# A change to a kernel

A Trainium2 kernel in Tile for eight cores. Each change is traced through the code before it is run; then its result is given, and at the end why.

## The inputs

From the reference program:

~~~python
kernel_name = 'mk_adaln_d1_jaxref_r8_2eb056'
~~~

The reference program's inputs, by name, type and shape, before any split over the cores:

~~~text
L0_attn_x: bfloat16 [2, 1024, 128]
L0_attn_W_dq: bfloat16 [128, 32]
L0_attn_W_uq: bfloat16 [32, 128]
L0_attn_W_dkv: bfloat16 [128, 32]
L0_attn_W_uk: bfloat16 [32, 128]
L0_attn_W_uv: bfloat16 [32, 128]
L0_attn_W_o: bfloat16 [128, 128]
L0_ffn_Wr1: bfloat16 [128, 32]
L0_ffn_br1: bfloat16 [32]
L0_ffn_Wr2: bfloat16 [32, 8]
L0_ffn_br2: bfloat16 [8]
L0_ffn_Ws1: bfloat16 [128, 512]
L0_ffn_bs1: bfloat16 [512]
L0_ffn_Ws2: bfloat16 [512, 128]
L0_ffn_bs2: bfloat16 [128]
L0_ffn_We1: bfloat16 [8, 128, 512]
L0_ffn_be1: bfloat16 [8, 512]
L0_ffn_We2: bfloat16 [8, 512, 128]
L0_ffn_be2: bfloat16 [8, 128]
L0_c: bfloat16 [2, 128]
L0_wmod: bfloat16 [128, 768]
~~~

## The kernel

This version passes the check below.

~~~python
import concourse.bass as bass
from concourse import mybir
import ml_dtypes
import numpy as np
F32 = mybir.dt.float32
BF16 = mybir.dt.bfloat16
ALU = mybir.AluOpType
ACTF = mybir.ActivationFunctionType
AX = mybir.AxisListType
ENG = mybir.EngineType
RG = [list(range(8))]
NEG = -1.0e30
S_LEN = 1024
NT = 8
NWARM = 0
T2 = 128
ORDER = [3, 7, 6, 5, 4, 2, 1, 0]
PIECES = [[3, 5, 6, 7], [0, 1, 2, 4]]
def runs(tiles):
    r = []
    for j, t in enumerate(tiles):
        if r and r[-1][1] + r[-1][2] == t:
            r[-1][2] += 1
        else:
            r.append([j, t, 1])
    return r
def input_shard_spec():
    cols = (None, ("core_b", "hbm"))
    return {
        "L0_attn_x": ("core_a", None, None),
        "L0_c": ("core_a", None),
        "L0_attn_W_uq": cols,
        "L0_attn_W_uk": cols,
        "L0_attn_W_uv": cols,
    }
def bc(ap, shape):
    return ap.to_broadcast(shape)
def kernel(tc, ins, outs):
    nc = tc.nc
    out = outs[0][:]
    ins = {k: v[:] for k, v in ins.items()}
    pe, act, dve, pool = nc.tensor, nc.scalar, nc.vector, nc.gpsimd
    import contextlib
    with contextlib.ExitStack() as ctx:
        ctx.enter_context(tc.manual_schedule(engines={ENG.Activation, ENG.PE, ENG.DVE, ENG.SP}))
        sb = ctx.enter_context(tc.sbuf_pool(name="sb", bufs=1))
        wk = ctx.enter_context(tc.sbuf_pool(name="wk", bufs=2))
        ps_mx = ctx.enter_context(tc.psum_pool(name="ps_mx", bufs=2))
        ps_ex = ctx.enter_context(tc.psum_pool(name="ps_ex", bufs=4))
        def bank(shape, dt, name):
            return ps_ex.tile(shape, dt, name=name, tag="ex")
        x = ins["L0_attn_x"]
        xs = sb.tile([128, NT, 128], BF16, name="xs")
        xr = x[0].rearrange("(t p) c -> p t c", p=128)
        crow = sb.tile([1, 128], BF16, name="crow")
        wmod = sb.tile([128, 6, 128], BF16, name="wmod")
        wmr = ins["L0_wmod"].rearrange("k (s d) -> k s d", s=6)
        wd = sb.tile([128, 64], BF16, name="wd")
        wu = sb.tile([32, 96], BF16, name="wu")
        for i, n in enumerate(("uq", "uk", "uv")):
            nc.gpsimd.dma_start(out=wu[:, 32 * i:32 * i + 32], in_=ins["L0_attn_W_" + n])
        nc.sync.dma_start(out=crow[:], in_=ins["L0_c"])
        nc.sync.dma_start(out=xs[:, 0:4, :], in_=xr[:, 0:4, :])
        nc.sync.dma_start(out=wd[:, 0:32], in_=ins["L0_attn_W_dq"])
        nc.sync.dma_start(out=wd[:, 32:64], in_=ins["L0_attn_W_dkv"])
        nc.sync.dma_start(out=wmod[:, 0:2, :], in_=wmr[:, 0:2, :])
        nc.sync.dma_start(out=xs[:, 4:8, :], in_=xr[:, 4:8, :])
        ftab = np.zeros((8, 128, 6), dtype=np.float32)
        for r in range(8):
            ftab[r, :, r // 4] = 1.0
            ftab[r, :, 2 + r % 4] = 1.0
        fd = nc.inline_tensor(ftab, name="c_flags")
        eye = np.eye(128, dtype=np.float32)
        mq = np.where(np.tril(np.ones((128, 128))) > 0, 0.0, NEG).astype(np.float32)
        cd = nc.inline_tensor(np.concatenate([eye, mq, mq.T], axis=1).astype(ml_dtypes.bfloat16), name="c_masks")
        masks = sb.tile([128, 3, 128], BF16, name="masks")
        nc.scalar.dma_start(out=masks[:], in_=cd[:].rearrange("p (a b) -> p a b", a=3))
        identb = masks[:, 0, :]
        maskq = masks[:, 1, :]
        maskt = masks[:, 2, :]
        identf = sb.tile([128, 128], F32, name="identf")
        wmask = sb.tile([128, 896], BF16, name="wmask")
        pool.memset(wmask[:, 0:384], 0.0)
        pool.memset(wmask[:, 512:896], 0.0)
        pool.tensor_copy(wmask[:, 384:512], maskq)
        wmaskt = sb.tile([128, 896], BF16, name="wmaskt")
        pool.memset(wmaskt[:, 0:384], 0.0)
        pool.memset(wmaskt[:, 512:896], 0.0)
        pool.tensor_copy(wmaskt[:, 384:512], maskt)
        cent = sb.tile([128, 128], F32, name="cent")
        wz = sb.tile([128, 512], BF16, name="wz")
        dve.memset(wz[:], 0.0)
        dm = ps_mx.tile([128, 2, 512], F32, name="dm", tag="mx")
        qps = ps_mx.tile([128, 2, 512], F32, name="qps", tag="mx")
        def warm(n):
            for _ in range(n):
                pe.matmul(dm[:, 0, :], lhsT=wz[:, 0:128], rhs=wz[:], start=True, stop=True)
        warm(4)
        act.preload_act_table(ACTF.Exp)
        ones1 = sb.tile([1, 1], BF16, name="ones1")
        dve.memset(ones1[:], 1.0)
        mhalf = sb.tile([128, NT], F32, name="mhalf")
        pool.memset(mhalf[:], -0.5)
        econst = sb.tile([128, 8], F32, name="econst")
        pool.memset(econst[:], 2.718281828459045)
        Qc = sb.tile([128, NT, 4, 32], BF16, name="Qc")
        Kc = sb.tile([128, NT, 4, 32], BF16, name="Kc")
        Vt = sb.tile([128, NT, 4, 32], BF16, name="Vt")
        dve.memset(Qc[:, :, :, 24:32], 0.0)
        dve.memset(Kc[:, :, :, 25:32], 0.0)
        dve.memset(Kc[:, :, :, 24:25], 1.0)
        pool.memset(Vt[:, :, :, 9:32], 0.0)
        pool.memset(Vt[:, :, :, 8:9], 1.0)
        cps = bank([128, 512], F32, "cps")
        pe.matmul(cps[:, 0:1], lhsT=crow[:], rhs=ones1[:], start=True, stop=True)
        warm(2)
        th = sb.tile([128, 1], F32, name="th")
        act.activation(th[:], cps[:, 0:1], ACTF.Tanh, scale=0.5)
        scu = sb.tile([128, 1], F32, name="scu")
        dve.scalar_tensor_tensor(scu[:], th[:], 1.0, cps[:, 0:1], ALU.add, ALU.mult)
        sc = sb.tile([128, 1], F32, name="sc")
        dve.tensor_scalar(sc[:], scu[:], 0.5, None, ALU.mult)
        sch = sb.tile([128, 2], BF16, name="sch")
        dve.tensor_scalar(sch[:, 0:1], scu[:], 0.5, None, ALU.mult)
        dve.tensor_tensor(sch[:, 1:2], sc[:], sch[:, 0:1], ALU.subtract)
        xT = sb.tile([128, S_LEN], BF16, name="xT")
        qkv = sb.tile([128, NT, 96], F32, name="qkv")
        st = sb.tile([128, NT, 6], F32, name="st")
        rstd = [sb.tile([128, 4], F32, name=f"rstd{i}") for i in range(2)]
        dd = [sb.tile([128, 4], F32, name=f"dd{i}") for i in range(2)]
        d2 = [sb.tile([128, 4], F32, name=f"d2{i}") for i in range(2)]
        s2 = [sb.tile([128, 4], F32, name=f"s2{i}") for i in range(2)]
        ve = [sb.tile([128, 4], F32, name=f"ve{i}") for i in range(2)]
        KQT = sb.tile([128, 2, S_LEN], BF16, name="KQT")
        KT = KQT[:, 0, :]
        QT = KQT[:, 1, :]
        KTs = sb.tile([128, S_LEN], BF16, name="KTs")
        QTm = sb.tile([128, S_LEN], BF16, name="QTm")
        def stats_a(ts):
            for t in ts:
                dve.bn_stats(st[:, t, :], xs[:, t, :])
        def stats_b(hf):
            stats_c(hf)
            stats_d(hf)
        def stats_c(hf):
            hs = slice(4 * hf, 4 * hf + 4)
            dve.tensor_tensor(dd[hf][:], st[:, hs, 1], st[:, hs, 4], ALU.subtract)
            dve.scalar_tensor_tensor(s2[hf][:], st[:, hs, 2], 128e-5, st[:, hs, 5], ALU.add, ALU.add)
        def stats_d(hf):
            dve.scalar_tensor_tensor(d2[hf][:], dd[hf][:], 0.25, dd[hf][:], ALU.mult, ALU.mult)
            dve.scalar_tensor_tensor(ve[hf][:], s2[hf][:], 1.0 / 128, d2[hf][:], ALU.mult, ALU.add)
            pool.tensor_tensor(rstd[hf][:], ve[hf][:], mhalf[:, 0:4], ALU.pow)
        def xtrans(hf):
            cs = slice(512 * hf, 512 * hf + 512)
            xps = bank([128, 4, 128], BF16, "xps")
            for j in range(4):
                pe.transpose(xps[:, j, :], xs[:, 4 * hf + j, :], identb)
            act.copy(xT[:, cs], xps[:].rearrange("p a b -> p (a b)"))
        dve.tensor_scalar(cent[:], identb, -1.0 / 128, None, ALU.add)
        stats_a(range(0, 4))
        stats_b(0)
        wps = bank([32, 256], BF16, "wps")
        pe.transpose(wps[:, 0:128], wd[:, 0:32], identb)
        pe.transpose(wps[:, 128:256], wd[:, 32:64], identb)
        wdt = sb.tile([32, 256], BF16, name="wdt")
        act.copy(wdt[:], wps[:])
        mps = bank([128, 512], F32, "mps")
        for i, seg in enumerate((1, 0)):
            pe.matmul(mps[:, i:i + 1], lhsT=wmod[:, seg, :], rhs=sch[:, 0:1], start=True, stop=False)
            pe.matmul(mps[:, i:i + 1], lhsT=wmod[:, seg, :], rhs=sch[:, 1:2], start=False, stop=True)
        ca1 = sb.tile([128, 1], F32, name="ca1")
        act.activation(ca1[:], mps[:, 0:1], ACTF.Copy, bias=1.0)
        sa1 = sb.tile([128, 1], F32, name="sa1")
        act.copy(sa1[:], mps[:, 1:2])
        weff_ps = bank([128, 512], F32, "weff_ps")
        pe.matmul(weff_ps[:, 0:32], lhsT=wdt[:, 0:128], rhs=wu[:, 0:32], start=True, stop=True)
        pe.matmul(weff_ps[:, 32:96], lhsT=wdt[:, 128:256], rhs=wu[:, 32:96], start=True, stop=True)
        wp = sb.tile([128, 96], F32, name="wp")
        xtrans(0)
        dve.tensor_scalar(wp[:], weff_ps[:, 0:96], ca1[:], None, ALU.mult)
        weff = sb.tile([128, 96], F32, name="weff")
        w2ps = bank([128, 512], F32, "w2ps")
        pe.matmul(w2ps[:, 0:96], lhsT=cent[:], rhs=wp[:], start=True, stop=True)
        wh = sb.tile([128, 96], BF16, name="wh")
        wl = sb.tile([128, 96], BF16, name="wl")
        act.copy(wh[:], w2ps[:, 0:96])
        act.copy(weff[:], weff_ps[:, 0:96])
        stats_a(range(4, 6))
        dve.tensor_tensor(wl[:], w2ps[:, 0:96], wh[:], ALU.subtract)
        stats_a(range(6, 8))
        xtrans(1)
        cst = sb.tile([128, 96], F32, name="cst")
        q4 = [qps[:, hf, :].rearrange("p (a b) -> p a b", a=4) for hf in range(2)]
        def qkv_mm(hf):
            for j in range(4):
                t = 4 * hf + j
                pe.matmul(q4[hf][:, j, 0:96], lhsT=xT[:, 128 * t:128 * t + 128], rhs=wh[:], start=True, stop=False)
                pe.matmul(q4[hf][:, j, 0:96], lhsT=xT[:, 128 * t:128 * t + 128], rhs=wl[:], start=False, stop=True)
        def qkv_ev(hf, c):
            hs = slice(4 * hf, 4 * hf + 4)
            w = c.stop - c.start
            dve.tensor_tensor(qkv[:, hs, c], q4[hf][:, :, c], bc(rstd[hf][:].unsqueeze(2), [128, 4, w]), ALU.mult)
        qf = [sb.tile([128, 4, 32], F32, name=f"qf{hf}") for hf in range(2)]
        def heads(ap):
            return ap.rearrange("p t (h d) -> p t h d", h=4)
        def k_split(hf):
            hs = slice(4 * hf, 4 * hf + 4)
            kin = heads(qkv[:, hs, 32:64])
            dve.tensor_copy(Kc[:, hs, :, 0:8], kin)
            act.copy(Kc[:, hs, :, 16:24], kin)
            dve.tensor_tensor(Kc[:, hs, :, 8:16], kin, Kc[:, hs, :, 0:8], ALU.subtract)
        def q_split(hf, eng):
            hs = slice(4 * hf, 4 * hf + 4)
            qin = heads(qf[hf][:])
            eng.tensor_tensor(qf[hf][:], qkv[:, hs, 0:32], bc(cst[:, 0:32].unsqueeze(1), [128, 4, 32]), ALU.add)
            eng.tensor_copy(Qc[:, hs, :, 0:8], qin)
            act.copy(Qc[:, hs, :, 8:16], qin)
            eng.tensor_tensor(Qc[:, hs, :, 16:24], qin, Qc[:, hs, :, 0:8], ALU.subtract)
        def act_ev(hf, c):
            for j in range(4):
                act.activation(qkv[:, 4 * hf + j, c], q4[hf][:, j, c], ACTF.Copy, scale=rstd[hf][:, j:j + 1])
        def split_v(hf):
            hs = slice(4 * hf, 4 * hf + 4)
            vf = sb.tile([128, 4, 32], F32, name=f"vf{hf}")
            pool.tensor_tensor(vf[:], qkv[:, hs, 64:96], bc(cst[:, 64:96].unsqueeze(1), [128, 4, 32]), ALU.add)
            pool.tensor_copy(Vt[:, hs, :, 0:8], heads(vf[:]))
        def ktrans(hf, i):
            cs = slice(512 * hf, 512 * hf + 512)
            src = (Kc, Qc)[i]
            tps = bank([128, 512], BF16, "ktps")
            for j in range(4):
                pe.transpose(tps[:, 128 * j:128 * j + 128],
                             src[:, 4 * hf + j, :, :].rearrange("p h d -> p (h d)"), identb)
            if i == 0:
                act.copy(KQT[:, i, cs], tps[:])
                for p in range(2):
                    nc.sync.dma_start(out=KTs[64 * p:64 * p + 64, cs], in_=KQT[64 - 64 * p:128 - 64 * p, 0, cs])
            elif hf:
                act.copy(KQT[:, i, cs], tps[:])
            else:
                dve.tensor_copy(KQT[:, i, cs], tps[:])
        CQ, CK, CV = slice(0, 32), slice(32, 64), slice(64, 96)
        qkv_mm(0)
        cops = bank([128, 512], F32, "cops")
        pe.matmul(cops[:, 0:96], lhsT=bc(sa1[:], [128, 128]), rhs=weff[:], start=True, stop=True)
        act.copy(cst[:], cops[:, 0:96])
        stats_c(1)
        qkv_ev(0, CK)
        qkv_ev(0, CQ)
        qkv_mm(1)
        k_split(0)
        stats_d(1)
        q_split(0, dve)
        warm(2)
        ktrans(0, 0)
        ktrans(0, 1)
        act_ev(1, slice(0, 96))
        q_split(1, pool)
        dve.tensor_copy(identf[:], identb)
        w1 = sb.tile([128, 9, 512], BF16, name="w1")
        w2 = sb.tile([128, 9, 4, 128], BF16, name="w2")
        nc.sync.dma_start(out=wmod[:, 2:6, :], in_=wmr[:, 2:6, :])
        wo = sb.tile([128, 128], BF16, name="wo")
        nc.sync.dma_start(out=wo[:], in_=ins["L0_attn_W_o"])
        pid = nc.sync.partition_id()
        flags = sb.tile([128, 6], F32, name="flags")
        nc.sync.dma_start(out=flags[:], in_=fd[bass.ds(pid, 1), :, :].rearrange("o p f -> (o p) f"))
        b1 = sb.tile([128, 128], BF16, name="b1")
        b2 = sb.tile([9, 128], BF16, name="b2")
        wr1 = sb.tile([128, 32], BF16, name="wr1")
        wr2 = sb.tile([33, 8], BF16, name="wr2")
        br1r = sb.tile([1, 32], BF16, name="br1r")
        FI = sb.tile([128, 6, 128], BF16, name="FI")
        dve.memset(b1[64:96, :], 0.0)
        r1s = [sb.tile([33, T2], BF16, name=f"r1_{i}") for i in range(2)]
        Gs = [sb.tile([T2, 9], BF16, name=f"G_{i}") for i in range(2)]
        for i in range(2):
            pool.memset(r1s[i][32:33, :], 1.0)
            pool.memset(Gs[i][:, 8:9], 1.0)
        iota8 = sb.tile([128, 8], F32, name="iota8")
        pool.iota(iota8[:], pattern=[[1, 8]], base=0, channel_multiplier=0,
                  allow_small_or_imprecise_dtypes=True)
        sbT = sb.tile([128, 1], F32, name="sbT")
        cbT = sb.tile([128, 1], F32, name="cbT")
        gs = sb.tile([128, 2, 128], F32, name="gs")
        gab = sb.tile([128, 2, 128], F32, name="gab")
        wob = sb.tile([128, 128], BF16, name="wob")
        br1 = sb.tile([32, 1], F32, name="br1")
        gbt = gab[:, 1, :]
        rgb = sb.tile([128, 128], F32, name="rgb")
        def clampg(dst, src, nm, shape):
            hi = wk.tile(shape, F32, name="hi" + nm, tag="ghi")
            lo = wk.tile(shape, F32, name="lo" + nm, tag="glo")
            sg = wk.tile(shape, F32, name="sg" + nm, tag="gsg")
            pool.tensor_scalar(hi[:], src, 0.25, None, ALU.max)
            pool.tensor_scalar(lo[:], src, -0.25, None, ALU.min)
            pool.tensor_scalar(sg[:], src, 0.0, None, ALU.is_ge)
            pool.tensor_tensor(hi[:], hi[:], lo[:], ALU.subtract)
            pool.tensor_tensor(hi[:], hi[:], sg[:], ALU.mult)
            pool.tensor_tensor(dst, hi[:], lo[:], ALU.add)
        def mod():
            gaps = bank([128, 512], F32, "gaps")
            for i, seg in enumerate((2, 5)):
                o = slice(128 * i, 128 * i + 128)
                for k in range(2):
                    pe.matmul(gaps[:, o], lhsT=bc(sch[:, k:k + 1], [128, 128]), rhs=wmod[:, seg, :],
                              start=(k == 0), stop=(k == 1))
            for i, seg in enumerate((3, 4)):
                for k in range(2):
                    pe.matmul(gaps[:, 256 + i:257 + i], lhsT=wmod[:, seg, :], rhs=sch[:, k:k + 1],
                              start=(k == 0), stop=(k == 1))
            pe.matmul(gaps[0:32, 260:261], lhsT=br1r[:], rhs=ones1[:], start=True, stop=True)
            act.copy(gs[:].rearrange("p b c -> p (b c)"), gaps[:, 0:256])
            act.copy(sbT[:], gaps[:, 256:257])
            act.activation(cbT[:], gaps[:, 257:258], ACTF.Copy, bias=1.0)
            act.copy(br1[:], gaps[0:32, 260:261])
            clampg(gab[:], gs[:], "a", [128, 2, 128])
            pool.tensor_tensor(wob[:], gab[:, 0, :], wo[:], ALU.mult)
        pm = sb.tile([128, NT, 2, 4], F32, name="pm")
        def chunks(qt):
            n = 128 * (qt + 1)
            return [(0, n)] if n <= 512 else [(0, 512), (512, n)]
        class MUnit:
            def __init__(self, qt, p, a, b):
                self.qt, self.p, self.a, self.b = qt, p, a, b
                self.last = b == 128 * (qt + 1)
            def masks(self):
                self.mx = ps_mx.tile([128, 2, 512], F32, name="mx", tag="mx")
                n = self.b - self.a
                w = 512
                pe.matmul(self.mx[:, 0, 0:w], lhsT=identb, rhs=wmask[:, 512 - n:512 - n + w] if self.last else wz[:],
                          start=True, stop=False, skip_group_check=True)
                if self.last:
                    for j in (1,):
                        pe.matmul(self.mx[:, j, self.b - 128 - self.a:self.b - self.a], lhsT=identb, rhs=maskq,
                                  start=True, stop=False, skip_group_check=True)
            def scores(self):
                qt, a, b, mx = self.qt, self.a, self.b, self.mx
                h0 = 2 * self.p
                for j in range(2):
                    hp = slice(32 * (h0 + j), 32 * (h0 + j) + 32)
                    pe.matmul(mx[:, j, 0:b - a], lhsT=QT[hp, 128 * qt:128 * qt + 128], rhs=KT[hp, a:b],
                              start=not self.last and j > 0, stop=True, skip_group_check=True,
                              tile_position=(32 * (h0 + j), 0))
                if a == 0 and self.last:
                    dve.tensor_reduce(Qc[:, qt, h0:h0 + 2, 24:25], mx[:, :, 0:b], AX.X, ALU.max, negate=True)
                else:
                    dve.tensor_reduce(pm[:, qt, a // 512, h0:h0 + 2], mx[:, :, 0:b - a], AX.X, ALU.max)
                    if a:
                        dve.tensor_reduce(Qc[:, qt, h0:h0 + 2, 24:25],
                                          pm[:, qt, :, h0:h0 + 2].rearrange("p s h -> p h s"), AX.X, ALU.max,
                                          negate=True)
        def fin(qt, p):
            q0 = 128 * qt
            rows = slice(64 - 64 * p, 128 - 64 * p)
            tps = bank([128, 512], F32, "ftps")
            pe.matmul(tps[rows, 0:128], lhsT=Qc[:, qt, 2 * p:2 * p + 2, :].rearrange("p h d -> p (h d)"), rhs=identb,
                      start=True, stop=True, tile_position=(0, 64 - 64 * p))
            act.copy(QTm[rows, q0:q0 + 128], tps[rows, 0:128])
        pts = {}
        tail = [False]
        class EUnit:
            def __init__(self, qt, p, a, b):
                self.qt, self.p, self.a, self.b = qt, p, a, b
                self.ks = list(range(a // 128, b // 128))
                self.last = b == 128 * (qt + 1)
            def masks(self):
                used = self.b - self.a
                if tail[0] and self.qt != 1:
                    self.ex2 = ps_mx.tile([128, 2, 512], F32, name="ex2", tag="mx")
                    self.exs = [self.ex2[:, 0, :], self.ex2[:, 1, :]]
                else:
                    self.ex2 = None
                    self.exs = [bank([128, 512], F32, "ex") for _ in range(2)]
                n = used if tail[0] else 512
                pe.matmul(self.exs[0][:, 0:n], lhsT=identb,
                          rhs=wmaskt[:, 512 - used:512 - used + n] if self.last else wz[:, 0:n],
                          start=True, stop=False, skip_group_check=True)
                if self.last:
                    for j in (1,):
                        pe.matmul(self.exs[j][:, used - 128:used], lhsT=identb, rhs=maskt, start=True,
                                  stop=False, skip_group_check=True)
            def scores(self):
                q0 = 128 * self.qt
                h0 = 2 * self.p
                for i, k in enumerate(self.ks):
                    for j in range(2):
                        g = (h0 + j + 2) % 4
                        hs_ = slice(32 * g, 32 * g + 32)
                        pe.matmul(self.exs[j][:, 128 * i:128 * i + 128], lhsT=KTs[hs_, 128 * k:128 * k + 128],
                                  rhs=QTm[hs_, q0:q0 + 128], start=(i == 0 and not self.last and j > 0), stop=True,
                                  skip_group_check=True, tile_position=(32 * g, 0))
            def exps(self):
                used = self.b - self.a
                h0 = 2 * self.p
                if self.ex2 is not None:
                    pt2 = wk.tile([128, 2, 512], BF16, name="pt2", tag="pt2", bufs=6)
                    act.activation(pt2[:, :, 0:used], self.ex2[:, :, 0:used], ACTF.Exp, scale=float(8 ** -0.5))
                    for j in range(2):
                        for i, k in enumerate(self.ks):
                            pts[self.qt, h0 + j, k] = pt2[:, j, 128 * i:128 * i + 128]
                    return
                for j in range(2):
                    pt = wk.tile([128, 512], BF16, name="pt", tag="pt", bufs=28)
                    act.activation(pt[:, 0:used], self.exs[j][:, 0:used], ACTF.Exp, scale=float(8 ** -0.5))
                    for i, k in enumerate(self.ks):
                        pts[self.qt, h0 + j, k] = pt[:, 128 * i:128 * i + 128]
        def piece_of(qt):
            for pi, tl in enumerate(PIECES):
                if qt in tl:
                    return pi, tl.index(qt)
        accs = {}
        snds = {}
        def fill(d, n):
            for _ in range(n):
                pe.matmul(d[:], lhsT=wz[:, 0:128], rhs=wz[:], start=True, stop=True)
        def pv(qt):
            abank = bank([128, 512], F32, "accT")
            accT = abank[:, 0:128]
            for k in range(qt + 1):
                for h in range(4):
                    pe.matmul(accT[32 * h:32 * h + 32, :], lhsT=Vt[:, k, h, :], rhs=pts[qt, h, k],
                              start=(k == 0), stop=(k == qt), skip_group_check=True, tile_position=(0, 32 * h))
            accs[qt] = wk.tile([128, 128], F32, name="accs", tag="accs", bufs=3)
            if tail[0]:
                dve.tensor_copy(accs[qt][:], accT)
            else:
                act.copy(accs[qt][:], accT)
        def norm(qt):
            pi, j = piece_of(qt)
            if pi not in snds:
                snds[pi] = sb.tile([128, 8, 4, 8], BF16, name=f"snd{pi}")
            nbank = bank([128, 512], F32, "nrm")
            nrm = nbank[:, 0:36]
            selr = identf[:].rearrange("p (h d) -> p h d", h=4)[:, :, 0:9]
            pe.matmul(nrm, lhsT=accs[qt][:], rhs=selr, start=True, stop=True)
            nv = nrm.rearrange("p (h d) -> p h d", h=4)
            rc = wk.tile([128, 4], F32, name="rc", tag="rc")
            dve.reciprocal(rc[:], nv[:, :, 8])
            dve.tensor_tensor(snds[pi][:, j:8:4, :, :], bc(nv[:, :, 0:8].unsqueeze(1), [128, 2, 4, 8]),
                              bc(rc[:].unsqueeze(1).unsqueeze(3), [128, 2, 4, 8]), ALU.mult)
        def norm_first(nt):
            if 1 not in snds:
                snds[1] = sb.tile([128, 8, 4, 8], BF16, name="snd1")
            nbank = bank([128, 512], F32, "nrm")
            selr = identf[:].rearrange("p (h d) -> p h d", h=4)[:, :, 0:9]
            for j in range(nt):
                pe.matmul(nbank[:, 36 * j:36 * j + 36], lhsT=accs[PIECES[1][j]][:], rhs=selr, start=True, stop=True,
                          skip_group_check=True)
            nv = nbank[:, 0:36 * nt].rearrange("p (t h d) -> p t h d", t=nt, h=4)
            rc = wk.tile([128, nt, 4], F32, name="rcf", tag="rcf")
            dve.reciprocal(rc[:], nv[:, :, :, 8])
            for g in range(2):
                dve.tensor_tensor(snds[1][:, 4 * g:4 * g + nt, :, :], nv[:, :, :, 0:8],
                                  bc(rc[:].unsqueeze(3), [128, nt, 4, 8]), ALU.mult)
        rcvs = {}
        def send(pi):
            rcv = sb.tile([128, 8, 32], BF16, name=f"rcv{pi}")
            with tc.collective(replica_groups=RG, shared_outs=[rcv[:]], sems=1) as cc:
                n = cc.remote_dma_broadcast_einops(rcv[:], snds[pi][:].rearrange("p s h d -> p s (h d)"),
                                                   remote_sem=cc.sems[0], rearrange="R p S f -> S p R f")
                cc.wait_inc(cc.sems[0], n, acquire=[rcv[:]])
            rcvs[pi] = rcv
        class Piece:
            pass
        def post_stages(pi):
            P = Piece()
            P.pi = pi
            def s0():
                atp = bank([128, T2], F32, "atp")
                for g in range(2):
                    pe.matmul(atp[:], lhsT=rcvs[pi][:, 4 * g:4 * g + 4, :].rearrange("p r f -> p (r f)"),
                              rhs=FI[:, g, :], start=(g == 0), stop=(g == 1))
                att_t = wk.tile([128, T2], BF16, name="att_t", tag="att_t")
                dve.tensor_copy(att_t[:], atp[:])
                P.att_t = att_t
            def s1():
                yps = bank([T2, 128], F32, "yps")
                for j, t in enumerate(PIECES[pi]):
                    pe.matmul(yps[:], lhsT=FI[:, 2 + j, :], rhs=xs[:, t, :], start=(j == 0), stop=False)
                pe.matmul(yps[:], lhsT=P.att_t[:], rhs=wob[:], start=False, stop=True)
                st2 = wk.tile([T2, 6], F32, name="st2", tag="st2")
                dve.bn_stats(st2[:], yps[:])
                mv = wk.tile([T2, 2], F32, name="mv", tag="mv")
                dve.bn_aggr(mv[:], st2[:])
                ve2 = wk.tile([T2, 1], F32, name="ve2", tag="ve2")
                dve.tensor_scalar(ve2[:], mv[:, 1:2], 1e-5, None, ALU.add)
                P.x1 = sb.tile([T2, 128], F32, name=f"x1_{pi}")
                act.copy(P.x1[:], yps[:])
                rs2 = wk.tile([T2, 1], F32, name="rs2", tag="rs2")
                pool.tensor_tensor(rs2[:], ve2[:], mhalf[0:T2, 0:1], ALU.pow)
                P.yps, P.mv, P.rs2 = yps, mv, rs2
            def s1b():
                yps, mv, rs2 = P.yps, P.mv, P.rs2
                xn = wk.tile([T2, 128], F32, name="xn", tag="xn")
                P.xg = sb.tile([T2, 128], F32, name=f"xg_{pi}")
                pool.tensor_tensor(P.xg[:], P.x1[:], rgb[:], ALU.mult)
                dve.tensor_scalar(xn[:], yps[:], mv[:, 0:1], rs2[:], ALU.subtract, ALU.mult)
                P.xn = xn
            def s2():
                htp = bank([128, T2], F32, "htp")
                pe.transpose(htp[:], P.xn[:], identf[0:T2, 0:T2])
                P.hT = wk.tile([128, T2], BF16, name="hT", tag="hT")
                dve.tensor_scalar(P.hT[:], htp[:], cbT[:], sbT[:], ALU.mult, ALU.add)
            def r0():
                rps = bank([32, T2], F32, "rps")
                pe.matmul(rps[:], lhsT=wr1[:], rhs=P.hT[:], start=True, stop=True)
                dve.tensor_scalar(r1s[pi][0:32, :], rps[:], br1[:], 0.0, ALU.add, ALU.max)
            def r1_():
                lps = bank([T2, 8], F32, "lps")
                pe.matmul(lps[:], lhsT=r1s[pi][:], rhs=wr2[:], start=True, stop=True)
                g8 = wk.tile([T2, 8], F32, name="g8", tag="g8")
                i8 = wk.tile([T2, 8], mybir.dt.uint32, name="i8", tag="i8")
                lg = wk.tile([T2, 8], F32, name="lg", tag="lg")
                dve.tensor_copy(lg[:], lps[:])
                dve.max_with_indices(g8[:], i8[:], lg[:])
                nb = wk.tile([T2, 1], F32, name="nb", tag="nb")
                dve.tensor_scalar(nb[:], g8[:, 0:1], -0.5, None, ALU.mult)
                P.t8 = wk.tile([T2, 8], F32, name="t8", tag="t8")
                act.activation(P.t8[:], g8[:], ACTF.Tanh, bias=nb[:], scale=0.5)
                i8f = wk.tile([T2, 2], F32, name="i8f", tag="i8f")
                dve.tensor_copy(i8f[:], i8[:, 0:2])
                oh = wk.tile([T2, 2, 8], F32, name="oh", tag="oh")
                for k in range(2):
                    dve.tensor_scalar(oh[:, k, :], iota8[0:T2, :], i8f[:, k:k + 1], 0.5, ALU.is_equal, ALU.mult)
                P.op = wk.tile([T2, 8], F32, name="op", tag="op")
                P.om = wk.tile([T2, 8], F32, name="om", tag="om")
                dve.tensor_tensor(P.op[:], oh[:, 0, :], oh[:, 1, :], ALU.add)
                dve.tensor_tensor(P.om[:], oh[:, 1, :], oh[:, 0, :], ALU.subtract)
            def r2():
                den = wk.tile([T2, 8], F32, name="den", tag="den")
                dve.tensor_scalar(den[:], P.t8[:], -1.0, 1.0, ALU.mult, ALU.add)
                rden = wk.tile([T2, 8], F32, name="rden", tag="rden")
                dve.reciprocal(rden[:], den[:])
                ge = wk.tile([T2, 8], F32, name="ge", tag="ge")
                dve.scalar_tensor_tensor(ge[:], P.t8[:], 1.0, rden[:], ALU.add, ALU.mult)
                gz = wk.tile([T2, 1], F32, name="gz", tag="gz")
                dve.reduce_sum(gz[:], ge[:], AX.X)
                gr = wk.tile([T2, 1], F32, name="gr", tag="gr")
                dve.reciprocal(gr[:], gz[:])
                gd = wk.tile([T2, 1], F32, name="gd", tag="gd")
                dve.scalar_tensor_tensor(gd[:], ge[:, 1:2], ge[:, 0:1], gr[:], ALU.subtract, ALU.mult)
                P.tw = wk.tile([T2, 1], F32, name="tw", tag="tw")
                act.activation(P.tw[:], gd[:], ACTF.Tanh, scale=0.25)
            def r3():
                P.wgt = wk.tile([T2, 8], F32, name="wgt", tag="wgt")
                dve.scalar_tensor_tensor(P.wgt[:], P.om[:], P.tw[:], P.op[:], ALU.mult, ALU.add)
                dve.tensor_copy(Gs[pi][:, 0:8], P.wgt[:])
            def r4():
                gtp = bank([9, T2], BF16, "gtp")
                pe.transpose(gtp[:], Gs[pi][:], identb[0:T2, 0:T2])
                P.GT = wk.tile([9, T2], BF16, name="GT", tag="GT")
                dve.tensor_copy(P.GT[:], gtp[:])
            return P, [s0, s1, s1b, s2, r0, r1_, r2, r3, r4]
        order = [0, 1, 2, 3, 4, 5, 6, 7, 8]
        def ffn_stages(P):
            pairs = [order[g:g + 2] for g in range(0, 9, 2)]
            hold = {}
            oph = {}
            hpss = {}
            def upb(gi):
                es = pairs[gi]
                hps = ps_mx.tile([128, 2, 512], F32, name="hps", tag="mx")
                for i, e in enumerate(es):
                    g, r = (2, 64) if e == 8 else (i, 32 * i + 4 * e)
                    gp = slice(32 * g, 32 * g + 32)
                    pe.matmul(hps[:, i, :].rearrange("p (j t) -> p j t", j=4), lhsT=b1[gp, :],
                              rhs=bc(identb[gp, r:r + 4].unsqueeze(2), [32, 4, T2]), start=True, stop=False,
                              skip_group_check=True, tile_position=(32 * g, 0))
                hpss[gi] = hps
            def up(gi):
                es = pairs[gi]
                if gi not in hpss:
                    upb(gi)
                hps = hpss[gi]
                for i, e in enumerate(es):
                    for j in range(4):
                        pe.matmul(hps[:, i, j * T2:j * T2 + T2], lhsT=w1[:, e, 128 * j:128 * j + 128], rhs=P.hT[:],
                                  start=False, stop=True, skip_group_check=True)
                a = wk.tile([128, 2, 512], BF16, name="aT", tag="aT", bufs=3)
                act.activation(a[:, 0:len(es), 0:4 * T2], hps[:, 0:len(es), 0:4 * T2], ACTF.Silu)
                hold[gi] = a
            def down(gi):
                es = pairs[gi]
                a = hold[gi]
                ops = bank([T2, 2, 128], F32, "ops")
                for i, e in enumerate(es):
                    for j in range(4):
                        pe.matmul(ops[:, i, :], lhsT=a[:, i, j * T2:j * T2 + T2], rhs=w2[:, e, j, :],
                                  start=(j == 0), stop=(j == 3 and e != 8))
                    if e == 8:
                        pe.matmul(ops[:, i, :], lhsT=P.GT[:], rhs=b2[:], start=False, stop=True)
                oph[gi] = ops
            def accum(gi):
                es = pairs[gi]
                ops = oph[gi]
                if gi == 0:
                    P.acc = sb.tile([T2, 128], F32, name=f"facc{P.pi}")
                for i, e in enumerate(es):
                    if e == 0:
                        dve.scalar_tensor_tensor(P.acc[:], ops[:, i, :], P.wgt[:, e:e + 1], P.xg[:], ALU.mult,
                                                 ALU.add)
                    elif e == 8:
                        P.osh = ops[:, i, :]
                    else:
                        dve.scalar_tensor_tensor(P.acc[:], ops[:, i, :], P.wgt[:, e:e + 1], P.acc[:], ALU.mult,
                                                 ALU.add)
            def done():
                pi = P.pi
                dve.tensor_tensor(P.acc[:], P.osh, P.acc[:], ALU.add)
                o = sb.tile([T2, 128], BF16, name=f"o{pi}")
                dve.tensor_tensor(o[:], P.acc[:], gbt, ALU.mult)
                og = sb.tile([T2, 8, 128], BF16, name=f"og{pi}")
                with tc.collective(replica_groups=RG, shared_outs=[og[:]], sems=1) as cc:
                    n = cc.remote_dma_broadcast_einops(og[:], o[:], remote_sem=cc.sems[0], repeat="R p f -> S p R f")
                    cc.wait_inc(cc.sems[0], n, acquire=[og[:]])
                for j, t0, n in runs(PIECES[pi]):
                    for b in range(2):
                        nc.sync.dma_start(
                            out=out[b, 128 * t0:128 * t0 + 128 * n, :].rearrange("(r p) c -> p r c", p=128),
                            in_=og[:, 4 * b + j:4 * b + j + n, :])
            return ([lambda gi=gi: up(gi) for gi in range(5)], [lambda gi=gi: down(gi) for gi in range(5)],
                    [lambda gi=gi: accum(gi) for gi in range(5)], [lambda gi=gi: upb(gi) for gi in range(5)], done)
        mlist = []
        for qt in ORDER:
            us = [MUnit(qt, p, a, b) for p in range(2) for a, b in chunks(qt)]
            mlist.extend([[u] for u in us] if qt > 1 else [us])
        ready, fins, todo = [], [], []
        left = {qt: 2 * len(chunks(qt)) for qt in ORDER}
        done_q = []
        cur = [0]
        PA, sA = post_stages(0)
        PB, sB = post_stages(1)
        def norm_q(qt):
            norm(qt)
            done_q.append(qt)
            for pi, tl in enumerate(PIECES):
                if qt in tl and all(t in done_q for t in tl):
                    send(pi)
        def flush_fins(i):
            while fins and fins[0][0] <= i:
                _, qt, p = fins.pop(0)
                fin(qt, p)
                ready.extend(EUnit(qt, p, a, b) for a, b in chunks(qt))
        def slot(i, mus):
            cur[0] = i
            if not mus:
                tail[0] = True
                flush_fins(i)
            eus = [ready.pop(0)] if ready else []
            if eus and ready and eus[0].qt <= 1 and tail[0]:
                eus.append(ready.pop(0))
            for mu in mus:
                mu.masks()
            for eu in eus:
                eu.masks()
            for mu in mus:
                mu.scores()
            for eu in eus:
                eu.scores()
            flush_fins(i - 2)
            for mu in mus:
                if mu.last:
                    fins.append((i, mu.qt, mu.p))
            for eu in eus:
                eu.exps()
            due = [f for d, f in todo if d <= i]
            todo[:] = [(d, f) for d, f in todo if d > i]
            for f in due:
                f()
            for qt in {eu.qt: 0 for eu in eus}:
                left[qt] -= sum(eu.qt == qt for eu in eus)
                if left[qt] == 0:
                    todo.append((i + 1, lambda qt=qt: pv(qt)))
                    todo.append((i + 2, lambda qt=qt: norm_q(qt)))
        def load_weights():
            nc.sync.dma_start(out=b1[0:32, :], in_=ins["L0_ffn_be1"].rearrange("e (j i) -> (e j) i", i=128))
            nc.sync.dma_start(out=b1[32:64, :], in_=ins["L0_ffn_be1"].rearrange("e (j i) -> (e j) i", i=128))
            nc.sync.dma_start(out=b1[64:68, :], in_=ins["L0_ffn_bs1"].rearrange("(j i) -> j i", i=128))
            nc.sync.dma_start(out=b2[0:8, :], in_=ins["L0_ffn_be2"])
            nc.sync.dma_start(out=b2[8:9, :], in_=ins["L0_ffn_bs2"].unsqueeze(0))
            nc.sync.dma_start(out=wr1[:], in_=ins["L0_ffn_Wr1"])
            nc.sync.dma_start(out=wr2[0:32, :], in_=ins["L0_ffn_Wr2"])
            nc.sync.dma_start(out=wr2[32:33, :], in_=ins["L0_ffn_br2"].unsqueeze(0))
            nc.sync.dma_start(out=br1r[:], in_=ins["L0_ffn_br1"].unsqueeze(0))
            nc.sync.dma_start(out=w1[:, 8, :], in_=ins["L0_ffn_Ws1"])
            nc.sync.dma_start(out=w2[:, 8, :, :], in_=ins["L0_ffn_Ws2"].rearrange("(j p) c -> p j c", p=128))
            for e0 in (0, 4):
                nc.sync.dma_start(out=w1[:, e0:e0 + 4, :], in_=ins["L0_ffn_We1"][e0:e0 + 4].rearrange("e c i -> c e i"))
                for e in range(e0, e0 + 4):
                    nc.sync.dma_start(out=w2[:, e, :, :],
                                      in_=ins["L0_ffn_We2"][e].rearrange("(j p) c -> p j c", p=128))
        def half_a():
            k_split(1)
        def half_b():
            ktrans(1, 1)
            ktrans(1, 0)
            act_ev(0, CV)
            split_v(0)
            split_v(1)
            for i in range(6):
                pool.tensor_scalar(FI[:, i, :], identb, flags[:, i:i + 1], None, ALU.mult)
            load_weights()
        for i, mu in enumerate(mlist):
            slot(i, mu)
            if i == 0:
                half_a()
            if i == 1:
                fin(*fins.pop(0)[1:])
                ready.extend(EUnit(3, 0, a, b) for a, b in chunks(3))
                dmx = bank([128, 512], F32, "dmx")
                for _ in range(4):
                    pe.matmul(dmx[:], lhsT=wz[:, 0:128], rhs=wz[:], start=True, stop=True)
                half_b()
            if i == 12:
                mod()
            if i == 16:
                dve.reciprocal(rgb[:], gbt)
        tail[0] = True
        late = [f for f in fins if f[1] <= 1]
        fins[:] = [f for f in fins if f[1] > 1]
        assert len(late) == 4
        flush_fins(len(mlist))
        def eu_all(eu):
            eu.masks()
            eu.scores()
            eu.exps()
        el = {qt: [e for e in ready if e.qt == qt] for qt in ORDER}
        uA, dA, cA, bA, finA = ffn_stages(PA)
        uB, dB, cB, bB, finB = ffn_stages(PB)
        a0, a1, a1b, a2, ar0, ar1, ar2, ar3, ar4 = sA
        b0, b1_, b1b, b2_, br0, br1_, br2, br3, br4 = sB
        def fin01():
            tps = bank([128, 512], F32, "ftps")
            for qt in range(2):
                for r in range(2):
                    rows = slice(64 - 64 * r, 128 - 64 * r)
                    pe.matmul(tps[rows, 128 * qt:128 * qt + 128],
                              lhsT=Qc[:, qt, 2 * r:2 * r + 2, :].rearrange("p h d -> p (h d)"), rhs=identb,
                              start=True, stop=True, tile_position=(0, 64 - 64 * r), skip_group_check=True)
            dve.tensor_copy(QTm[:, 0:256], tps[:, 0:256])
            for _, qt, p in late:
                el[qt].extend(EUnit(qt, p, a, b) for a, b in chunks(qt))
        def E(qt):
            for e in el[qt]:
                eu_all(e)
        def filler(n):
            d = bank([128, 512], F32, "fill")
            fill(d, n)
        lead = [f for _, f in todo] if not el[4] else [lambda: pv(4), lambda: norm_q(4)]
        seq = [lambda: E(4), lambda: E(2), fin01, a0, lambda: E(1), lambda: E(0),
               lambda: act.preload_act_table(ACTF.Silu), lead[0], a1, lambda: pv(2), lambda: filler(2), lead[1],
               lambda: pv(1), lambda: pv(0), a1b, lambda: filler(1), bA[0], a2, lambda: norm_first(3), lambda: send(1),
               ar0, uA[0], ar1, uA[1], ar2, dA[0], b0, ar3, cA[0], uA[2], b1_, dA[1], cA[1], uA[3], ar4, b1b, dA[2],
               cA[2], uA[4], b2_, br0, dA[3], cA[3], uB[0], br1_, dA[4], br2, cA[4], uB[1], br3, finA, dB[0], cB[0],
               uB[2], br4, dB[1], cB[1], uB[3], dB[2], cB[2], uB[4], dB[3], cB[3], dB[4], cB[4], finB]
        for f in seq:
            f()
~~~

## The check

Each version is built for the chip and then run in the instruction-level simulator with its race detector on. The run must end, and the outputs must be finite and agree with the reference within bounds. A version can fail by a data race, a semaphore race, a deadlock, NaN or inf, wrong values, a read of memory that it has not written, or a refusal by the build. The simulator fills memory that was never written with NaN and refuses most reads of bytes that still belong to an earlier tile. Tile gives a tile its slot at its first write; tiles of one tag take their slots in the order in which the code first writes them, while other ready work may be reordered; a deadlock over slots is found when the kernel is built.

## Change 1, to the kernel above

~~~diff
--- before.py
+++ after.py
@@ -12,7 +12,7 @@
 NEG = -1.0e30
 S_LEN = 1024
 NT = 8
-NWARM = 0
+PE_BIAS = ()
 T2 = 128
 ORDER = [3, 7, 6, 5, 4, 2, 1, 0]
 PIECES = [[3, 5, 6, 7], [0, 1, 2, 4]]
@@ -280,6 +280,7 @@
         iota8 = sb.tile([128, 8], F32, name="iota8")
         pool.iota(iota8[:], pattern=[[1, 8]], base=0, channel_multiplier=0,
                   allow_small_or_imprecise_dtypes=True)
+        b1T = sb.tile([128, 36], F32, name="b1T")
         sbT = sb.tile([128, 1], F32, name="sbT")
         cbT = sb.tile([128, 1], F32, name="cbT")
         gs = sb.tile([128, 2, 128], F32, name="gs")
@@ -310,6 +311,10 @@
                     pe.matmul(gaps[:, 256 + i:257 + i], lhsT=wmod[:, seg, :], rhs=sch[:, k:k + 1],
                               start=(k == 0), stop=(k == 1))
             pe.matmul(gaps[0:32, 260:261], lhsT=br1r[:], rhs=ones1[:], start=True, stop=True)
+            pe.matmul(gaps[:, 264:296], lhsT=b1[0:32, :], rhs=identb[0:32, 0:32], start=True, stop=True)
+            pe.matmul(gaps[:, 296:300], lhsT=b1[64:96, :], rhs=identb[64:96, 64:68], start=True, stop=True,
+                      tile_position=(64, 0))
+            act.copy(b1T[:], gaps[:, 264:300])
             act.copy(gs[:].rearrange("p b c -> p (b c)"), gaps[:, 0:256])
             act.copy(sbT[:], gaps[:, 256:257])
             act.activation(cbT[:], gaps[:, 257:258], ACTF.Copy, bias=1.0)
@@ -560,6 +565,9 @@
             hpss = {}
             def upb(gi):
                 es = pairs[gi]
+                if gi not in PE_BIAS:
+                    hpss[gi] = ps_mx.tile([128, 2, 512], F32, name="hps", tag="mx")
+                    return
                 hps = ps_mx.tile([128, 2, 512], F32, name="hps", tag="mx")
                 for i, e in enumerate(es):
                     g, r = (2, 64) if e == 8 else (i, 32 * i + 4 * e)
@@ -576,8 +584,15 @@
                 for i, e in enumerate(es):
                     for j in range(4):
                         pe.matmul(hps[:, i, j * T2:j * T2 + T2], lhsT=w1[:, e, 128 * j:128 * j + 128], rhs=P.hT[:],
-                                  start=False, stop=True, skip_group_check=True)
+                                  start=(j == 0 and gi not in PE_BIAS), stop=True, skip_group_check=True)
                 a = wk.tile([128, 2, 512], BF16, name="aT", tag="aT", bufs=3)
+                if gi not in PE_BIAS:
+                    for i, e in enumerate(es):
+                        for j in range(4):
+                            act.activation(a[:, i, j * T2:j * T2 + T2], hps[:, i, j * T2:j * T2 + T2], ACTF.Silu,
+                                           bias=b1T[:, 4 * e + j:4 * e + j + 1])
+                    hold[gi] = a
+                    return
                 act.activation(a[:, 0:len(es), 0:4 * T2], hps[:, 0:len(es), 0:4 * T2], ACTF.Silu)
                 hold[gi] = a
             def down(gi):
~~~

### Trace

1. The hunks, in the diff's order.
 - `NWARM = 0` becomes `PE_BIAS = ()`.
 - `b1T = sb.tile([128, 36], F32, name="b1T")` is new: 144 bytes a partition.
 - `mod()` gains two matmuls into `gaps` (tag `ex`, one bank), columns 264:296 and 296:300, and `act.copy(b1T[:], gaps[:, 264:300])`.
 - `upb` makes the `hps` tile (tag `mx`) and returns without writing it, for every `gi` outside `PE_BIAS`, which is all of them.
 - `up` changes `start` to `(j == 0 and gi not in PE_BIAS)`, and replaces the one Silu per pair with one per 128-column slice, with `bias=b1T[:, 4 * e + j:4 * e + j + 1]`.

2. Removed name. Does any line still use `NWARM`? The kernel calls `warm(4)` and `warm(2)` with literals and never names it. `PE_BIAS` is a module-level empty tuple, so `gi not in PE_BIAS` is true for 0 to 4. Closed.

3. Values in `b1T`. `load_weights` writes `b1[0:32, :]` from `"e (j i) -> (e j) i"`, so row 4e+j holds slice j of expert e. The first new matmul computes `b1[0:32].T @ I32`, so column 264+4e+j is that row laid along partitions. The second uses rows 64 to 95 with `identb[64:96, 64:68]`, whose ones lie at rows 64 to 67; columns 296 to 299 hold rows 64 to 67. Rows 68 to 95 are multiplied by zero, and must be finite: `dve.memset(b1[64:96, :], 0.0)` writes them. For e=0, j=0 the bias index is 0; for e=5, j=2 it is 22; for e=8, j=3 it is 35, the last column. The values are bf16 inputs multiplied by one, hence exact in fp32. The mapping is right.

4. Who writes `b1` before the read? `half_b()` runs after slot 1 and calls `load_weights()`; `mod()` runs after slot 12. The `b1` DMAs are the first on SP there, ahead of `br1r`, which `mod()` already reads. Tile puts the waits on the tile accesses. The memset of `b1[64:96, :]` is traced before the DMA of `b1[64:68, :]`, so the overlap is an ordered write after write. No cycle arises: those DMAs wait on nothing that comes from `mod()`. Closed.

5. Bits inside `gaps`. Does `start=True` spoil an open group? The k loops close each group before the next opens, and each later group uses other columns. The Trainium skill's PSUM page states that the clear touches bits, not data, so columns 0:258 and 260 keep their values. The first new matmul is complete in itself, so its data survives the clear by the second. Closed for values.

6. Row tiles inside `gaps`. The two new matmuls are neighbours on PE:
 `pe.matmul(gaps[:, 264:296], lhsT=b1[0:32, :], rhs=identb[0:32, 0:32], ...)`
 `pe.matmul(gaps[:, 296:300], lhsT=b1[64:96, :], ..., tile_position=(64, 0))`.
 The first contracts 32 partitions from partition 0, so its row tile is rows 0:32. The second is at rows 64:96. Both have M=128, so both cover all four column groups and write all four quadrants of the same bank. Does queue order suffice? The PSUM page says that different row tiles are not able to access one PSUM bank at the same time, that software must synchronise them, and that two TensorE writes from different row tiles of one tiling mode into one bank and quadrant raise the collision. The TensorE page says that matmuls on distinct row groups run concurrently, about 4 ns apart. Completion in program order does not separate the accesses: 32 columns and 4 columns stream at overlapping times.

7. Does Tile supply the missing order? Its bank tracking gives two TensorE instructions queue order only, which is stated to be enough except across row tiles; each row tile should have its own PSUM tile. Here both write one tile, `gaps`, with disjoint columns. There is no data dependence of the second on the first, and no instruction lies between them. A possible accident is a wait on the second: its operand `b1[64:96]` has its own DMA, but that landed many slots earlier, and a wait for data is not a wait for the first matmul. Nothing separates them.

8. Is the same pattern harmless elsewhere in the code? In `MUnit.scores` the row tiles 32*(h0+j) write `mx[:, j, ...]`, one bank per j. In `EUnit.scores` they write `exs[j]`, again one bank per row tile. The old `upb` put `i=0` and `i=1` in row groups 0 and 1 but in banks `hps[:, 0]` and `hps[:, 1]`. The mask matmuls before the scores use all 128 rows, which overlap the row tile that follows. `fin01` and `pv` share a bank over column tiles, which is allowed. No existing pair puts disjoint row tiles into one bank of one PSUM tile, so the new pair is a first.

9. Slots of tag `mx`. `bA[0]` now creates `hps` without a write; its slot is given at the first matmul of `uA[0]`. Between them `a2`, `norm_first(3)`, `send(1)` and `ar0` use only tag `ex` or SBUF. Later `up` calls `upb` itself. The order of first writes is gi = 0, 1, 2, 3, 4 and then PB's, with two slots, each released by the Silu reads. Closed.

10. Bits in `hps`. With j=0, `start=True` clears the bits of the 2 KiB bank `hps[:, i, :]` and overwrites columns 0:128. j=1, 2, 3 have `start=False` and meet clear bits, so they overwrite columns 128:512. Each bank i has its own clear. All contract 128 rows, so no row-tile question arises. The previous tile's data cannot leak in. Closed.

11. The Silu calls. For gi=0, i=0 and 1, j=0..3: eight calls of 128 columns; for gi=4 one expert, four calls, and `down(4)` reads only `a[:, 0]`. The bias is a [128,1] fp32 SBUF operand, legal for ACTIVATE, which computes func(scale·in+bias). `b1T` is written by the `act.copy` in slot 12, and Tile traces that write before these reads. The values equal the old PE-added bias up to rounding. Closed.

12. Weighing. Values, initialisation, slots and waits all hold. The one fault found is step 6: two adjacent TensorE writes from row tiles 0 and 64 into the single bank of `gaps`, with only queue order between them. It is met in `mod()`, before the FFN. What stays uncertain is how strictly the simulator flags this pair. The forecast is a PSUM bank conflict reported between the two new bias transposes.

Verdict before the run: it fails with a data race (chance of passing: 40 in 100).

### Result

The version failed with a data race.

~~~text
concourse.bass_interp.WorkerRaceCondition: Worker process crashed during simulation: 1 (exit code 1), 2 (exit code 1), 3 (exit code 1), 4 (exit code 1), 5 (exit code 1), 6 (exit code 1), 7 (exit code 1), 8 (exit code 1)
Worker 1 raised bass_rust.PsumBankConflict: PSUM bank conflict (core 0): PE WRITE(gaps_692) and the earlier PE WRITE(gaps_692) both use PSUM bank 6, partitions 0-31, and nothing orders them: the earlier instruction is PE instruction #514 and engine PE is only synchronized with PE instructions through #470. PSUM collision: two Tensor Engine matmuls from different row tiles (stationary operands at SBUF partitions 0 and 64, tiling mode 32x128) write the same PSUM bank quadrant (partitions 0-127 and 0-127) without ordering. The PE array runs different row tiles of one tiling mode concurrently; on  [cut]
Prior Instruction I-702 :  PE Matmult out=[dt.float32@gaps_692_set+264:[[512, 128], [1, 32]]] in=[dt.bfloat16@masks_122_set:[[384, 32], [1, 32]], dt.bfloat16@b1_309_set:[[128, 32], [1, 128]]] start_tensor_calc=True stop_tensor_calc=True tile_size=(32, 128) tile_position=(0, 0) ldweights=False  layer=timed_kernel
Current Instruction I-703 :  PE Matmult out=[dt.float32@gaps_692_set+296:[[512, 128], [1, 4]]] in=[dt.bfloat16@masks_122_set+24640:[[384, 32], [1, 4]], dt.bfloat16@b1_309_set+8192:[[128, 32], [1, 128]]] start_tensor_calc=True stop_tensor_calc=True tile_size=(32, 128) tile_position=(64, 0) ldweights=False  update:S[PE_88]+=11 layer=timed_kernel
Prior Instruction Traceback:
File "kernel.py", line 731, in kernel
mod()
File "kernel.py", line 314, in mod
pe.matmul(gaps[:, 264:296], lhsT=b1[0:32, :], rhs=identb[0:32, 0:32], start=True, stop=True)
~~~

## Trying a fix

Step 6 found this fault. I-702 is its `gaps[:, 264:296]` matmul at tile (0, 0), I-703 its `gaps[:, 296:300]` matmul at (64, 0): both are 32x128 tiles, in PSUM bank 6, with PE synchronized only through #470, before #514. The message is cut after "concurrently; on". A repair needs separate banks.

~~~diff
--- before.py
+++ after.py
@@ -313,7 +313,9 @@
             pe.matmul(gaps[0:32, 260:261], lhsT=br1r[:], rhs=ones1[:], start=True, stop=True)
             pe.matmul(gaps[:, 264:296], lhsT=b1[0:32, :], rhs=identb[0:32, 0:32], start=True, stop=True)
-            pe.matmul(gaps[:, 296:300], lhsT=b1[64:96, :], rhs=identb[64:96, 64:68], start=True, stop=True,
+            bsps = bank([128, 512], F32, "bsps")
+            pe.matmul(bsps[:, 0:4], lhsT=b1[64:96, :], rhs=identb[64:96, 64:68], start=True, stop=True,
                       tile_position=(64, 0))
-            act.copy(b1T[:], gaps[:, 264:300])
+            act.copy(b1T[:, 0:32], gaps[:, 264:296])
+            act.copy(b1T[:, 32:36], bsps[:, 0:4])
             act.copy(gs[:].rearrange("p b c -> p (b c)"), gaps[:, 0:256])
             act.copy(sbT[:], gaps[:, 256:257])
~~~

Row tile 64 now writes a PSUM tile of its own, live beside `gaps`, so no bank holds both row tiles. The two copies fill columns 0 to 31 and 32 to 35 of `b1T`. The risk is one more tile in the four slots of tag `ex`, but the tiles before it have all their readers traced before `mod()`, so no cycle is expected. Biases, start flags and the late first write of `hps` hold by the trace; an unseen second fault remains possible. Chance of passing: 88 in 100.

The patched version passed the check.

The run confirms that a PSUM tile for the row-64 matmul removes the reported conflict, that the `ex` slots build without a deadlock, and that the outputs agree; the patched version was not run on a chip. The patch cures the fault and keeps the whole change, for one more bank and one more ACT copy. The forecast's "have all their readers traced before `mod()`" is true only of tiles older than `gaps`, whose readers stand inside `mod()`. Its "A repair needs separate banks" is too strict: an order between the two matmuls, or a contraction over all 128 rows, would also keep the two row tiles from meeting.

## Why change 1 failed

The deciding rule is in the message and in the Trainium skill's PSUM page: different row tiles may not write one bank at the same time, and software must order them. Before the change, the 128-row matmuls into `gaps` shared it only with the `br1r` matmul at row 0, so no two disjoint row tiles met. A chip is exposed too: the page measured error 1004 for such pairs at four or more fp32 columns per matmul, and these have 32 and 4. This pair on a chip: not run.

The trace in hindsight. The forecast of the trace was right, by the right cause. Steps 6 and 7 decided it and hold. Step 7's "landed many slots earlier" is a guess about DMA timing, and nothing rests on it. Step 12's doubt, how strictly the simulator flags the pair, is settled: it reports exactly these two matmuls. The patched version keeps the unwritten `hps` allocation, the bit clearing at j=0 and the per-slice Silu bias of steps 9 to 11, and passes with them, as it does with step 3's column mapping; on a chip, not run.

To carry over. When small matmuls with fewer than 128 contraction rows are added to a shared PSUM tile, compare the start partitions of their stationary operands: different row tiles of one tiling mode that write the same quadrant of a bank need a cure, such as separate banks, an ordering, one common start partition, or a full 128-row contraction with every added row written, finite and met by zeros in the other operand, even if their columns are disjoint.
